# A change to a kernel

A Trainium2 kernel in Tile for eight cores. Each change is traced through the code before it is run; then its result is given, and at the end why.

## The inputs

From the reference program:

~~~python
kernel_name = 'mk_adj_preln_d1_adj_128_044989'
_drawn_inputs = setup_float32
def setup_float32(seed: int = 0):
    np.random.seed(seed)
    _w = jnp.asarray
    def _rec_inputs():
        import jax
        import jax.numpy as jnp
        _gk = jax.random.key(0)
        x = -0.003407 + 1.001 * jax.random.normal(jax.random.fold_in(_gk, 1), (3327, 128), jnp.float32)
        _a = jax.random.bernoulli(jax.random.fold_in(_gk, 2), 0.00240457, (3327, 3327))
        _a = jnp.logical_or(_a, jnp.swapaxes(_a, -1, -2))
        _a = jnp.logical_or(_a, jnp.eye(3327, dtype=bool))
        _af = _a.astype(jnp.float32)
        _af = _af * jax.random.uniform(jax.random.fold_in(_gk, 3), (3327, 3327), jnp.float32, 0.05, 5.06092)
        adj = _af
        return x, adj
    x, adj = _rec_inputs()
    def _L0_gnn_setup():
        import jax, jax.numpy as jnp
        import numpy as np
        N = 1024
        D = 128
        H = 8
        key = jax.random.key(0)
        ks = jax.random.split(key, 7)
        s = (D * H) ** (-0.5)
        return {'x': jax.random.normal(ks[0], (N, D), dtype=jnp.float32), 'spatial_encoding': jax.random.normal(ks[1], (N, N), dtype=jnp.float32), 'edge_encoding': jax.random.normal(ks[2], (N, N), dtype=jnp.float32), 'Wq': jax.random.normal(ks[3], (D * H, D), dtype=jnp.float32) * s, 'Wk': jax.random.normal(ks[4], (D * H, D), dtype=jnp.float32) * s, 'Wv': jax.random.normal(ks[5], (D * H, D), dtype=jnp.float32) * s, 'Wo': jax.random.normal(ks[6], (D, D * H), dtype=jnp.float32) * s}
    _L0_gnn_all = _L0_gnn_setup()
    _L0_gnn_in = {k: v for k, v in _L0_gnn_all.items() if k in ('Wq', 'Wk', 'Wv', 'Wo', )}
    del _L0_gnn_all
    return {
        "x": x,
        "adj": adj,
        "L0_gnn_Wq": _L0_gnn_in["Wq"],
        "L0_gnn_Wk": _L0_gnn_in["Wk"],
        "L0_gnn_Wv": _L0_gnn_in["Wv"],
        "L0_gnn_Wo": _L0_gnn_in["Wo"],
    }
def setup_float32(seed=0):
    import zlib
    import numpy as np
    out = dict(_drawn_inputs(seed))
    spreads = {}
    factors = {'L0_gnn_Wq': 8.0, 'L0_gnn_Wk': 8.0}
    for name, (base, spread) in spreads.items():
        noise = np.random.default_rng([zlib.crc32(name.encode()), seed]).standard_normal(out[name].shape)
        drawn = base * np.exp(spread * noise) if base else spread * noise
        out[name] = jnp.asarray(drawn.astype(out[name].dtype))
    for name, factor in factors.items():
        out[name] = (out[name] * factor).astype(out[name].dtype)
    return out
def setup_inputs():
    return {k: jnp.asarray(v).astype(jnp.bfloat16) for k, v in setup_float32(0).items()}
~~~

## The kernel

This version passes the check below. Parts that the changes do not touch are left out, as marked.

~~~python
import concourse.bass as bass
import concourse.tile as tile
from concourse import mybir
BF = mybir.dt.bfloat16
F32 = mybir.dt.float32
ACTF = mybir.ActivationFunctionType
ALU = mybir.AluOpType
AX = mybir.AxisListType
N = 3327
NP = 3328
D = 128
NB = 26
GN = 4
NQ = NP // GN
J = NQ // 104
CH = 416
NCH = NQ // CH
HL = 64
NQUAD = HL // 4
RT = 13
EB = 11
LIMIT = 60.0
HS = N * 8
TILE = 131072
SEGS = [(4 * q * HS // TILE, min(RT, (4 * (q + 1) * HS + 519) // TILE + 1)) for q in range(NQUAD)]
SCALE = 128.0 ** -0.5
def input_shard_spec():
    return {}
def kernel(tc, ins, outs):
    nc = tc.nc
# ... lines 31 to 33 left out
    def geo(eng):
        pid = eng.partition_id()
        return pid // 4, pid % 4
    hg_s, ng_s = geo(nc.sync)
    hg_g, ng_g = geo(nc.gpsimd)
    from contextlib import ExitStack
    PE, ACT, DVE = mybir.EngineType.PE, mybir.EngineType.Activation, mybir.EngineType.DVE
    with ExitStack() as st0:
        cp = st0.enter_context(tc.sbuf_pool(name="const", bufs=1))
        dp = st0.enter_context(tc.tile_pool(name="dram", bufs=1, space=bass.MemoryType.DRAM))
        st = st0.enter_context(ExitStack())
        ps = st.enter_context(tc.psum_pool(name="ps", bufs=1))
        wp = st.enter_context(tc.sbuf_pool(name="work", bufs=2))
        ap_ = st.enter_context(tc.sbuf_pool(name="apool", bufs=3))
        st_adj = ExitStack()
        adjp = st_adj.enter_context(tc.sbuf_pool(name="adjp", bufs=5))
        ms = st0.enter_context(ExitStack())
        ms.enter_context(tc.manual_schedule(
            engines={PE, ACT, DVE, mybir.EngineType.Pool, mybir.EngineType.SP}))
        def sc_tile(shape, dt):
            return ps.tile(shape, dt, tag="sc", bufs=2, name="sc")
        def misc_tile(shape, dt):
            return ps.tile(shape, dt, tag="misc", bufs=1, name="misc")
        def a_tile():
            return ap_.tile([128, 12, CH], BF, tag="A", name="A")
        seg = [{c: dp.tile([(t1 - t0) * TILE + 40960], BF, name="seg%d%s" % (i, c)) for c in "qkv"}
               for i, (t0, t1) in enumerate(SEGS)]
        full = {c: dp.tile([RT * TILE + 40960], BF, name="full" + c) for c in "qkv"}
        oflat = dp.tile([(RT + 1) * TILE], BF, name="oflat")
        mtab = dp.tile([4], F32, name="mtab")
        xs = cp.tile([128, RT, D], BF, name="xs")
        xsrc = x[bass.ds(hg_s * 1663, RT * 128), :].rearrange("(t p) d -> p t d", p=128)
        wts = {}
        def load_w(c, w):
            wn = wp.tile([128, 8, D], BF, name="wn", bufs=4)
            nc.sync.dma_start(wn[:], w[:, :].rearrange("(p t) d -> p t d", p=128))
            wts[c] = wn
        def load_adj(j, an, pad=-30000.0, fill=False, eng=nc.gpsimd):
            r0 = ng_s * NQ + j
            eng.memset(an[0:104, N:NP], pad)
            if j < J - 1:
                nc.sync.dma_start(an[0:104, 0:N], adj[bass.ds(r0, 104, 8), :])
            else:
                nc.sync.dma_start(an[0:96, 0:N], adj[bass.ds(r0, 96, 8), :])
                nc.sync.dma_start(an[96:103, 0:N], adj[bass.ds(r0 + 96 * 8, 7, 8), :])
                nc.sync.dma_start(an[103:104, 0:N], adj[bass.ds((ng_s * 3327 + 2) // 4 + 831, 1), :])
            if fill:
                nc.sync.dma_start(an[104:112, 0:N], adj[0:8, :])
                nc.sync.dma_start(an[104:112, N:NP], adj[0:8, 0:1])
            return an
        def ad_tile(shape):
            return adjp.tile(shape, BF, tag="ad", name="ad")
# ... lines 86 to 88 left out
        identb = cp.tile([128, 128], BF, name="identb")
        identf = cp.tile([128, 128], F32, name="identf")
        nc.gpsimd.memset(identf[:], 0.0)
        nc.gpsimd.affine_select(out=identf[:], in_=identf[:], compare_op=ALU.not_equal, fill=1.0,
                                base=0, pattern=[[-1, 128]], channel_multiplier=1)
        eps = cp.tile([128, 1], F32, name="eps")
        nc.vector.memset(eps[:], 1e-5)
        nc.vector.tensor_copy(identb[:], identf[:])
        an_pro = [a_tile()[:].rearrange("p a b -> p (a b)") for j in range(3)]
        an_pro.append(wp.tile([128, NB, 128], BF, name="KT")[:].rearrange("p a b -> p (a b)"))
        load_adj(0, an_pro[0])
        load_w("v", Wv)
        load_adj(1, an_pro[1])
        load_adj(2, an_pro[2], fill=True)
        Kp = cp.tile([128, NB, 4, 32], BF, name="Kp")
        Qp = cp.tile([112, J, 4, 32], BF, name="Qp")
        Vp = [cp.tile([128, NB, 4, 32], BF, name="Vp%d" % i) for i in range(2)]
        nc.gpsimd.memset(Kp[:], 0.0)
        nc.gpsimd.memset(Qp[:], 0.0)
        nc.gpsimd.memset(Vp[0][:], 0.0)
        nc.gpsimd.memset(Vp[0][:, :, :, 8:9], 1.0)
        mv = cp.tile([128, RT, 2], F32, name="mv")
        rstd = cp.tile([128, RT, 1], F32, name="rstd")
        hT = cp.tile([128, RT * 128], BF, name="hT")
        def ln_stat(t):
            s6 = wp.tile([128, 6], F32, name="s6")
            nc.vector.bn_stats(s6[:], xs[:, t, :])
            nc.vector.bn_aggr(mv[:, t, :], s6[:])
        def ln_rstd(t0, t1):
            sd = wp.tile([128, RT, 1], F32, name="sd")
            nc.scalar.activation(sd[:, t0:t1, :], mv[:, t0:t1, 1:2], ACTF.Sqrt, bias=eps[:])
            nc.vector.reciprocal(rstd[:, t0:t1, :], sd[:, t0:t1, :])
        def ln_apply(t, h):
            nc.vector.tensor_scalar(h, xs[:, t, :], mv[:, t, 0:1], rstd[:, t, :], ALU.subtract, ALU.mult)
        WT = {}
        side = [0]
        def side_tile(shape, dt):
            side[0] += 1
            return misc_tile(shape, dt) if side[0] % 2 else ps.tile(shape, dt, tag="av", bufs=1, name="avp")
        def prep_w(c):
            pt = side_tile([128, 1024], BF)
            for t in range(8):
                nc.tensor.transpose(pt[:, t * 128:(t + 1) * 128], wts[c][:, t, :], identb[:])
            wt = cp.tile([128, 8, 128], BF, name="WT" + c)
            nc.vector.tensor_copy(wt[:], pt[:].rearrange("d (t p) -> d t p", t=8))
            WT[c] = wt[:].rearrange("d t p -> d p t")
        def store_rows(t, c, sb, which):
            for i, (t0, t1) in enumerate(SEGS):
                if t0 <= t < t1 and i in which:
                    nc.sync.dma_start(seg[i][c][(t - t0) * TILE:(t - t0 + 1) * TILE]
                                      .rearrange("(p f) -> p f", p=128), sb[:])
        def store_full(t, c, sb):
            nc.sync.dma_start(full[c][t * TILE:(t + 1) * TILE].rearrange("(p f) -> p f", p=128), sb[:])
        qk2 = {c: cp.tile([128, 128, 1], F32, name="max2" + c) for c in "qk"}
        for c in "qk":
            nc.gpsimd.memset(qk2[c][:], 0.0)
        def norms(c, sb):
            n2 = wp.tile([128, 128, 1], F32, name="n2", bufs=4)
            for u in range(2):
                sq = wp.tile([128, 64, 8], F32, name="sq", bufs=1)
                v = sb[:, u * 512:(u + 1) * 512].rearrange("p (n c) -> p n c", c=8)
                nc.gpsimd.tensor_tensor(sq[:], v, v, ALU.mult)
                for w in (4, 2):
                    nc.gpsimd.tensor_tensor(sq[:, :, 0:w], sq[:, :, 0:w], sq[:, :, w:2 * w], ALU.add)
                nc.gpsimd.tensor_tensor(n2[:, u * 64:(u + 1) * 64, :], sq[:, :, 0:1], sq[:, :, 1:2], ALU.add)
            return lambda: nc.vector.tensor_tensor(qk2[c][:], qk2[c][:], n2[:], ALU.max)
        def flush_upds():
            for upd in upds:
                upd()
            upds.clear()
            yield "free"
        def project(t, c):
            sb = wp.tile([128, 1024], BF, name="pj", bufs=3)
            for u in range(2):
                pp = misc_tile([128, 512], F32)
                nc.tensor.matmul(pp[:], hT[:, t * 128:(t + 1) * 128], WT[c][:, u * 64:(u + 1) * 64, :],
                                 start=True, stop=True)
                yield "dve"
                nc.vector.tensor_copy(sb[:, u * 512:(u + 1) * 512], pp[:])
                if u == 0:
                    yield "pe"
            store_rows(t, c, sb, range(NQUAD))
            store_full(t, c, sb)
            proj_done.add((t, c))
            if c in "qk":
                upds.append(norms(c, sb))
        proj_done = set((0, c) for c in "kqv")
        def project0(c):
            sb = wp.tile([128, 8, D], BF, name="wn", bufs=4)[:].rearrange("p t d -> p (t d)")
            for u in range(2):
                pp = side_tile([128, 512], F32)
                nc.tensor.matmul(pp[:], hT[:, 0:128], WT[c][:, u * 64:(u + 1) * 64, :], start=True, stop=True)
                (nc.vector.tensor_copy if u == 0 else nc.scalar.copy)(sb[:, u * 512:(u + 1) * 512], pp[:])
            store_rows(0, c, sb, [0])
            return sb
        def store0_rest(c):
            store_rows(0, c, sb0[c], range(1, NQUAD))
        def heads_view(t, base, rows, parts):
            return (t[bass.ds(base, 4 * HS)].rearrange("(a r) -> a r", a=4)[:, 0:rows * 8]
                    .rearrange("a (p f) -> p a f", p=parts))
        class Prep:
            def __init__(self, q):
                self.q = q
                self.base = hg_s * 512 + (4 * q * HS - SEGS[q][0] * TILE)
                self.KT = wp.tile([128, NB, 128], BF, name="KT")
                self.QT = wp.tile([128, J, 112], BF, name="QT")
                self.kn = wp.tile([128, 4, 208], BF, name="kn")
                self.vn = wp.tile([128, 4, 208], BF, name="vn")
                self.qn = wp.tile([104, 4, J * 8], BF, name="qn")
                self.vp = Vp[q % 2]
            def load_kv(self, c, dst):
                for a in range(4):
                    nc.sync.dma_start(dst[:, a, :], seg[self.q][c][bass.ds(self.base + a * HS, NP * 8)]
                                      .rearrange("(p f) -> p f", p=128))
            def load_k(self):
                self.load_kv("k", self.kn)
            def load_q(self):
                nc.sync.dma_start(self.qn[:], heads_view(seg[self.q]["q"], self.base + ng_s * (NQ * 8), NQ, 104))
            def load_v(self):
                self.load_kv("v", self.vn)
            def pads(self):
                nc.gpsimd.tensor_copy(Kp[:, :, :, 0:8], self.kn[:].rearrange("p a (b c) -> p b a c", c=8))
                nc.gpsimd.tensor_copy(Qp[0:104, :, :, 0:8], self.qn[:].rearrange("p a (b c) -> p b a c", c=8))
            def transposes(self):
                nc.sync.dma_start_transpose(self.KT[:], Kp[:].rearrange("p b a c -> p (b a c)"))
                nc.sync.dma_start_transpose(self.QT[:], Qp[:].rearrange("p b a c -> p (b a c)"))
            def transposes_pe(self):
                pt = sc_tile([128, 3, 1024], BF)
                for b in range(24):
                    nc.tensor.transpose(pt[:, b // 8, (b % 8) * 128:(b % 8 + 1) * 128],
                                        Kp[:, b].rearrange("p a c -> p (a c)"), identb[:])
                for g in range(3):
                    nc.vector.tensor_copy(self.KT[:, 8 * g:8 * g + 8, :],
                                          pt[:, g, :].rearrange("p (b k) -> p b k", k=128))
                pt = sc_tile([128, 2, 1024], BF)
                for b in range(24, NB):
                    nc.tensor.transpose(pt[:, 0, (b - 24) * 128:(b - 23) * 128],
                                        Kp[:, b].rearrange("p a c -> p (a c)"), identb[:])
                for j in range(J):
                    nc.tensor.transpose(pt[:, 1, j * 112:(j + 1) * 112],
                                        Qp[:, j].rearrange("p a c -> p (a c)"), identb[0:112, 0:112])
                nc.vector.tensor_copy(self.QT[:], pt[:, 1, 0:J * 112].rearrange("p (j q) -> p j q", q=112))
                nc.vector.tensor_copy(self.KT[:, 24:NB, :], pt[:, 0, 0:256].rearrange("p (b k) -> p b k", k=128))
            def pad_v(self):
                nc.gpsimd.tensor_copy(self.vp[:, :, :, 0:8], self.vn[:].rearrange("p a (b c) -> p b a c", c=8))
        def quad_prep(q):
            p = Prep(q)
            p.load_k()
            p.load_q()
            p.load_v()
            p.pads()
            p.transposes()
            p.pad_v()
            return p.KT, p.QT, p.vp
        E = cp.tile([128, NB, NQ], BF, name="E")
        def early_perm(j):
            anp = ad_tile([112, NB, 128])
            r = 104 if j < 2 else 112
            nc.vector.tensor_copy(anp[0:r], an_pro[j][0:r, 0:NP].rearrange("p (m b) -> p b m", b=NB))
            return anp
        def early_E(j, anp):
            pt = sc_tile([128, 3, 1024], BF)
            for b in range(NB):
                nc.tensor.transpose(pt[:, b // 9, (b % 9) * 104:(b % 9 + 1) * 104], anp[0:104, b, :],
                                    identb[0:104, 0:104])
            for g in range(3):
                nb = min(9, NB - 9 * g)
                nc.scalar.activation(E[:, 9 * g:9 * g + nb, j * 104:(j + 1) * 104],
                                     pt[:, g, 0:nb * 104].rearrange("p (b q) -> p b q", b=nb),
                                     ACTF.Exp, scale=2.0)
        def late_load(j):
            an = load_adj(j, ad_tile([112, NP]), fill=True, eng=nc.vector)
            yield
            anp = ad_tile([112, NB, 128])
            nc.vector.tensor_copy(anp[:], an[:].rearrange("p (m b) -> p b m", b=NB))
            et_load(j, anp)
        def et_load(j, anp):
            ets[j] = ad_tile([128, NB, 112])
            nc.sync.dma_start_transpose(ets[j][:], anp[:].rearrange("p b m -> p (b m)"))
        def late_exp(j, g):
            nb = min(9, NB - g)
            nc.scalar.activation(E[:, g:g + nb, j * 104:(j + 1) * 104], ets[j][:, g:g + nb, 0:104],
                                 ACTF.Exp, scale=2.0)
        late = {2: [lambda: next(lgen[4], 0)], 6: [lambda: next(lgen[5], 0)], 7: [lambda: next(lgen[6])],
                15: [lambda: next(lgen[6], 0), lambda: next(lgen[7])], 22: [lambda: next(lgen[7], 0)]}
        for j, i0 in ((3, 1), (4, 13), (5, 17), (6, 23), (7, 31)):
            for n in range(3):
                late.setdefault(i0 + n, []).append(lambda j=j, n=n: late_exp(j, 9 * n))
        h01 = wp.tile([128, 2, D], BF, name="h01", bufs=1)
        ln_stat(0)
        ln_stat(1)
        ln_rstd(0, 2)
        for t in range(2):
            ln_apply(t, h01[:, t, :])
        pt0 = sc_tile([128, 256], BF)
        for t in range(2):
            nc.tensor.transpose(pt0[:, t * 128:(t + 1) * 128], h01[:, t, :], identb[:])
        nc.vector.tensor_scalar_max(hT[:, 0:256], pt0[:], 0.0)
        prep_w("k")
        prep_w("q")
        sb0 = {"k": project0("k")}
        sb0["q"] = project0("q")
        load_adj(3, an_pro[3], fill=True)
        anp0 = early_perm(0)
        p0 = Prep(0)
        p0.load_k()
        p0.load_q()
        early_E(0, anp0)
        anp1 = early_perm(1)
        anp2 = early_perm(2)
        prep_w("v")
        early_E(1, anp1)
        ets = {}
        et_load(2, anp2)
        anp3 = early_perm(3)
        sb0["v"] = project0("v")
        p0.pads()
        et_load(3, anp3)
        p0.load_v()
        p0.transposes_pe()
        upds = [norms(c, sb0[c]) for c in "qk"]
        for g in range(0, NB, 9):
            late_exp(2, g)
        p0.pad_v()
        prepped = p0.KT, p0.QT, p0.vp
        lgen = {j: late_load(j) for j in range(4, J)}
        next(lgen[4])
        next(lgen[5])
        zt = cp.tile([128, 256], BF, name="zt")
        nc.vector.memset(zt[:], 0.0)
# ... lines 319 to 327 left out
        wo_n = wp.tile([128, 8, 128], BF, name="wn", bufs=4)
        nc.sync.dma_start(wo_n[:], Wo[:, :].rearrange("p (t k) -> p t k", t=8))
        m4 = cp.tile([1, 4], F32, name="m4")
        nc.gpsimd.memset(m4[:], 1.0)
        nc.gpsimd.memset(m4[:, 3:4], 0.0)
        qmask = cp.tile([104, J], F32, name="qmask")
        nc.gpsimd.memset(qmask[:], 1.0)
        def setup_rest():
            nc.gpsimd.dma_start(mtab[:].rearrange("(o f) -> o f", o=1), m4[:])
            nc.gpsimd.dma_start(qmask[103:104, J - 1:J], mtab[bass.ds(ng_g, 1)].rearrange("(o f) -> o f", o=1))
            for t in range(RT + 1):
                nc.gpsimd.dma_start(oflat[t * TILE:(t + 1) * TILE].rearrange("(p r f) -> p r f", p=128, f=256),
                                    zt[:].unsqueeze(1).broadcast_to([128, 4, 256]))
                yield
            for c in "qkv":
                store_full(0, c, sb0[c])
                yield
        def prep_wo():
            pt = misc_tile([128, 1024], BF)
            for t in range(8):
                nc.tensor.transpose(pt[:, t * 128:(t + 1) * 128], wo_n[:, t, :], identb[:])
                if t % 4 == 3:
                    yield "pe" if t == 3 else "dve"
            nc.vector.tensor_copy(WTo[:], pt[:].rearrange("p (t d) -> p t d", t=8))
        WTo = cp.tile([128, 8, 128], BF, name="WTo")
        ysend = cp.tile([128, EB * 128 + 8], BF, name="ysend")
        ylast = cp.tile([128, RT - EB, 128], BF, name="ylast")
        groups = []
        for q in range(NQUAD):
            for c in range(NCH):
                for m0 in range(0, NB, 3):
                    nm = min(3, NB - m0)
                    for g0 in range(0, 4 * nm, 3):
                        groups.append((q, c, m0, nm, g0, min(3, 4 * nm - g0)))
        osbs = {}
        stored = set()
        ydone = set()
        tail = every11 = None
        def finish_unit(q, c, avp):
            avs = wp.tile([128, CH], F32, name="avs")
            nc.vector.tensor_copy(avs[:], avp[:])
            yield "pe"
            pt = misc_tile([104, 4, 128], F32)
            for s in range(2):
                nc.tensor.transpose(pt[:, s, :], avs[:, s * 104:(s + 1) * 104], identf[:])
            yield "pe"
            for s in range(2, 4):
                nc.tensor.transpose(pt[:, s, :], avs[:, s * 104:(s + 1) * 104], identf[:])
            yield "dve"
            osb = osbs[q]
            pv = pt[:].rearrange("p s (a c) -> p s a c", a=4)
            rec = wp.tile([104, 4, 4, 1], F32, name="rec")
            nc.vector.reciprocal(rec[:], pv[:, :, :, 8:9])
            nc.vector.tensor_tensor(rec[:], rec[:],
                                    qmask[:, 4 * c:4 * c + 4].unsqueeze(2).unsqueeze(3).broadcast_to([104, 4, 4, 1]),
                                    ALU.mult)
            nc.vector.tensor_tensor(osb[:, :, 4 * c:4 * c + 4, :].rearrange("p a j c -> p j a c"),
                                    pv[:, :, :, 0:8], rec[:].broadcast_to([104, 4, 4, 8]), ALU.mult)
            if c == NCH - 1:
                eng, hg, ng = (nc.sync, hg_s, ng_s) if q >= NQUAD - 2 else (nc.gpsimd, hg_g, ng_g)
                eng.dma_start(heads_view(oflat, hg * 512 + 4 * q * HS + ng * (NQ * 8), NQ, 104),
                              osb[:].rearrange("p a j c -> p a (j c)"))
                stored.add(q)
        def proj_out(k, last=False):
            OT = wp.tile([128, 8, 128], BF, name="OT")
            src = oflat[k * TILE:(k + 1) * TILE].rearrange("(p f) -> p f", p=128)
            if last:
                O = wp.tile([128, 1024], BF, name="O", bufs=1)
                nc.sync.dma_start(O[:], src)
                yield "wait"
                yield "pe"
                pt = misc_tile([128, 1024], BF)
                for t in range(8):
                    nc.tensor.transpose(pt[:, t * 128:(t + 1) * 128], O[:, t * 128:(t + 1) * 128], identb[:])
                    if t == 3:
                        yield "pe"
                yield "dve"
                nc.vector.tensor_copy(OT[:], pt[:].rearrange("p (t r) -> p t r", t=8))
            else:
                nc.sync.dma_start_transpose(OT[:], src)
                yield "wait"
            yield "pe"
            py = misc_tile([128, 128], F32)
            for t in range(8):
                nc.tensor.matmul(py[:], OT[:, t, :], WTo[:, t, :], start=(t == 0), stop=(t == 7))
                if t == 3:
                    yield "pe"
            yield "dve"
            nc.vector.tensor_copy(ysend[:, k * 128:(k + 1) * 128] if k < EB else ylast[:, k - EB, :], py[:])
            ydone.add(k)
        def hT_rest():
# ... lines 419 to 424 left out
            hall = wp.tile([128, RT - 2, D], BF, name="hall", bufs=1)
# ... lines 426 to 433 left out
        amax = cp.tile([128, 4 * J], F32, name="amax")
        nc.gpsimd.memset(amax[:], 0.0)
        ftab = dp.tile([384], F32, name="ftab")
        nc.gpsimd.memset(ysend[:, EB * 128:], 0.0)
        def adj_stat(j):
            an = load_adj(j, ad_tile([112, NP]), pad=0.0)
            yield "wait"
            for n in range(4):
                yield "slow"
                nc.vector.tensor_reduce(amax[0:104, 4 * j + n:4 * j + n + 1], an[0:104, 832 * n:832 * (n + 1)],
                                        AX.X, ALU.max, apply_absolute_value=True)
        def make_flag():
            st3 = cp.tile([128, 3], F32, name="st3")
# ... lines 447 to 451 left out
            row = wp.tile([128, 64, 8], F32, name="sq", bufs=1)[0:1].rearrange("o a b -> o (a b)")[:, 0:384]
            nc.gpsimd.dma_start(row, ftab[:].rearrange("(o f) -> o f", o=1))
            yield "wait"
            m3 = cp.tile([1, 3, 1], F32, name="m3")
            nc.vector.tensor_reduce(m3[:, :, 0], row.rearrange("o (p f) -> o f p", f=3), AX.X, ALU.max)
            lim = cp.tile([1, 1], F32, name="lim")
# ... lines 458 to 461 left out
            qk = cp.tile([1, 1], F32, name="qk")
# ... lines 463 to 467 left out
        def early_exchange():
            st_adj.close()
            fp = st.enter_context(tc.sbuf_pool(name="fin", bufs=1))
            every = fp.tile([128, 8, EB * 128 + 8], BF, name="every")
            with tc.collective(replica_groups=[list(range(8))], shared_outs=[every[:]], sems=1) as cc:
                (recv,) = cc.sems
                cc.remote_dma_broadcast_einops(every[:], ysend[:], remote_sem=recv, repeat="R p f -> S p R f")
                cc.wait_inc(recv, 16, acquire=[every[:]])
            ev = every[:, :, 0:EB * 128].rearrange("p r (k d) -> p r k d", d=128)
            xr = fp.tile([128, 2, EB, 128], BF, name="xr")
            xb = fp.tile([128, 2, 2, 128], BF, name="xb")
            for hg in range(2):
                r0 = 1663 * hg
                nc.sync.dma_start(xr[:, hg], x[r0:r0 + EB * 128, :].rearrange("(t p) d -> p t d", p=128))
                nc.sync.dma_start(xb[:, hg], x[r0 + EB * 128:r0 + RT * 128, :].rearrange("(t p) d -> p t d", p=128))
            e0 = fp.tile([128, 4, 128], F32, name="acc", bufs=1)[0:1, 0, :]
            nc.gpsimd.tensor_tensor(e0, ev[0:1, 4, 0, :], ev[0:1, 5, 0, :], ALU.add)
            nc.gpsimd.tensor_tensor(e0, e0, ev[0:1, 6, 0, :], ALU.add)
            nc.gpsimd.tensor_tensor(e0, e0, ev[0:1, 7, 0, :], ALU.add)
            e127 = fp.tile([128, 128], F32, name="e127")
            nc.gpsimd.memset(e127[:], 0.0)
            nc.gpsimd.dma_start(e127[127:128, :], e0)
            for hg in range(2):
                for k0 in range(0, EB, 4):
                    kn_ = min(4, EB - k0)
                    acc = fp.tile([128, 4, 128], F32, name="acc", bufs=1)[:, 0:kn_, :]
                    xk = xr[:, hg, k0:k0 + kn_, :]
                    nc.gpsimd.tensor_tensor(acc, xk, ev[:, 4 * hg, k0:k0 + kn_, :], ALU.add)
                    for r in range(1, 4):
                        nc.gpsimd.tensor_tensor(xk if r == 3 else acc, acc, ev[:, 4 * hg + r, k0:k0 + kn_, :], ALU.add)
            x12 = fp.tile([128, 2, 2, 128], F32, name="x12")
            nc.gpsimd.tensor_copy(x12[:], xb[:])
            nc.gpsimd.tensor_tensor(x12[:, 0, 1, :], x12[:, 0, 1, :], e127[:], ALU.add)
            return fp, xr, x12, every
        def swap(k):
            ev2 = tail[0].tile([128, 8, 128], BF, name="every%d" % k)
            with tc.collective(replica_groups=[list(range(8))], shared_outs=[ev2[:]], sems=1) as cc:
                (recv,) = cc.sems
                cc.remote_dma_broadcast_einops(ev2[:], ylast[:, k - EB, :], remote_sem=recv, repeat="R p f -> S p R f")
                cc.wait_inc(recv, 16, acquire=[ev2[:]])
            return ev2
        def sum_tile(k, ev2, bg):
            for hg in range(2):
                if bg:
                    yield "pe"
                pt = (misc_tile([128, 128], F32) if bg or hg else
                      ps.tile([128, 128], F32, tag="av", bufs=1, name="avp"))
                for r in range(4):
                    nc.tensor.matmul(pt[:], identb[:], ev2[:, 4 * hg + r, :], start=(r == 0), stop=(r == 3))
                if bg:
                    yield "dve"
                f2 = wp.tile([128, 128], BF, name="fin2")
                nc.vector.tensor_tensor(f2[:], tail[2][:, hg, k - EB, :], pt[:], ALU.add)
                r0 = 1663 * hg + k * 128
                (nc.scalar if hg and not bg else nc.sync).dma_start(out[r0:r0 + 128, :], f2[:])
            yield "free"
        def early_out(xr):
            nc.sync.dma_start(out[0:EB * 128, :].rearrange("(t p) d -> p t d", p=128), xr[:, 0])
            nc.sync.dma_start(out[1664:1791, :], xr[1:128, 1, 0, :])
            nc.sync.dma_start(out[1791:1663 + EB * 128, :].rearrange("(t p) d -> p t d", p=128), xr[:, 1, 1:])
# ... lines 528 to 534 left out
            def __init__(self, gen, ready=0):
                self.gen, self.need, self.ready = gen, "pe", ready
        def run_one(i, pe_ok, force=False):
            cur = state["cur"]
            if fin and (cur is None or cur.need in ("wait", "free", "slow", "hold")):
                if cur is not None:
                    (waiting if cur.need == "wait" else lane).appendleft(cur)
                cur = state["cur"] = fin.popleft()
            if cur is not None and cur.need == "wait" and cur.ready > i and not force:
                waiting.append(cur)
                cur = state["cur"] = None
            if cur is None:
                if waiting and (waiting[0].ready <= i or force or not lane):
                    cur = waiting.popleft()
                elif lane:
                    cur = lane.popleft()
                else:
                    return
                if not isinstance(cur, Task):
                    cur = Task(cur)
                state["cur"] = cur
            if not force and (i < max(cur.ready, state["gap"]) or (cur.need in ("pe", "slow") and not pe_ok)):
                return
            try:
                prev = cur.need
                cur.need = next(cur.gen)
                if prev == "pe" and cur.need == "dve":
                    cur.need = next(cur.gen)
                    prev = "dve"
                cur.ready = i + (8 if cur.need in ("wait", "hold") else 2 if cur.need == "brief" else 3 if cur.need == "slow" else 1)
            except StopIteration:
                state["cur"] = None
                prev = "dve"
            if prev == "dve":
                state["gap"] = i + 3
        def run_two(i):
            if state["cur2"] is None:
                if not lane2:
                    return
                state["cur2"] = lane2.popleft()
            if i < state["ready2"]:
                return
            try:
                next(state["cur2"])
                state["ready2"] = i + 3
            except StopIteration:
                state["cur2"] = None
        def drain_lane(i, upto=None):
            while (state["cur"] is not None or lane or fin or waiting) and (upto is None or not upto <= proj_done):
                run_one(i, True, True)
        pend_mul, pend_av = deque(), deque()
        done_k = 0
        A = avp = None
        ops = {0: prepped}
        LAG = 5
        def emit_av(q, c, m, Atile, ml, av_t):
            vp = ops[q][2]
            for a in range(4):
                nc.tensor.matmul(av_t[32 * a:32 * a + 32, :], vp[:, m, a, :], Atile[:, 4 * ml + a, :],
                                 start=(m == 0), stop=(m == NB - 1), tile_position=(0, 32 * a))
        def emit_mul(i, args):
            q, c, m, Atile, ml, _ = args
            Am = Atile[:, 4 * ml:4 * ml + 4, :]
            nc.vector.tensor_tensor(Am, Am, E[:, m:m + 1, c * CH:c * CH + CH].broadcast_to([128, 4, CH]), ALU.mult)
            pend_av.append((i, args))
        for i, (q, c, m0, nm, g0, gn) in enumerate(groups):
            if m0 == 0 and g0 == 0:
                avp = ps.tile([128, CH], F32, tag="av", bufs=1, name="avp")
                if c == 0:
                    osbs[q] = wp.tile([104, 4, J, 8], BF, name="osb")
                    if q:
                        lane.append(flush_upds())
                    if q == 0:
                        for cc in "kqv":
                            lane.append(project(1, cc))
                        lane.append(flush_upds())
                    if 0 < q < RT - 2:
                        for cc in "kqv":
                            lane.append(project(q + 2, cc))
                    if 2 <= q < 2 + J:
                        lane.append(adj_stat(q - 2))
                    if q == 12:
                        lane.append(make_flag())
                    if q == 0:
                        lane.append(hT_rest())
                        for cc in "kqv":
                            lane.append(project(2, cc))
                        lane.append(prep_wo())
                        lane2.append(setup_rest())
                elif q + 1 < NQUAD:
                    drain_lane(i, {(t, cc) for t in range(*SEGS[q + 1]) for cc in "kqv"})
                    ops[q + 1] = quad_prep(q + 1)
            while done_k < RT - 1 and (TILE * (done_k + 1) - 1) // (4 * HS) in stored:
                lane.append(proj_out(done_k, q >= NQUAD - 2))
                done_k += 1
            if q == NQUAD - 1 and tail is None and (len(ydone) >= EB or c == 1):
                if c == 1:
                    drain_lane(i)
                tail = early_exchange()
            if q == NQUAD - 1 and tail is not None and every11 is None and EB in ydone:
                every11 = swap(EB)
            if q == NQUAD - 1 and c == 1 and m0 == 21 and g0 == 0:
                lane.append(sum_tile(EB, every11, True))
            if q == NQUAD - 1 and c == 1 and m0 == 18 and g0 == 0:
                early_out(tail[1])
                anyf = cp.tile([1, 1], F32, name="anyf")
                nc.vector.tensor_reduce(anyf[:], tail[3][0:1, :, EB * 128], AX.X, ALU.max)
                anyi = cp.tile([1, 1], mybir.dt.int32, name="anyi")
                nc.vector.tensor_copy(anyi[:], anyf[:])
            if g0 == 0:
                A = a_tile()
            KT, QT, _ = ops[q]
            sc = sc_tile([128, 3, 512], F32)
            for s in range(gn):
                m, a = m0 + (g0 + s) // 4, (g0 + s) % 4
                nc.tensor.matmul(sc[:, s, 0:CH], KT[32 * a:32 * a + 32, m, :],
                                 QT[32 * a:32 * a + 32, 4 * c:4 * c + 4, 0:104], start=True, stop=True)
            nc.scalar.activation(A[:, g0:g0 + gn, :], sc[:, 0:gn, 0:CH], ACTF.Exp, scale=SCALE)
            for f in late.pop(i, []):
                f()
            if i > 42:
                run_two(i)
            had_av = False
            while pend_av and pend_av[0][0] <= i - LAG:
                _, args = pend_av.popleft()
                emit_av(*args)
                had_av = True
                if args[2] == NB - 1:
                    f = finish_unit(args[0], args[1], args[5])
                    next(f)
                    fin.append(Task(f, i + 3))
            run_one(i, not had_av)
            while pend_mul:
                emit_mul(i - 1, pend_mul.popleft())
            for ml in range(nm if i >= len(groups) - 3 else 0):
                b0, b1 = max(g0, 4 * ml), min(g0 + gn, 4 * ml + 4)
                if b0 < b1:
                    m = m0 + ml
                    nc.vector.tensor_tensor(A[:, b0:b1, :], A[:, b0:b1, :],
                                            E[:, m:m + 1, c * CH:c * CH + CH].broadcast_to([128, b1 - b0, CH]),
                                            ALU.mult)
                    if b1 == 4 * ml + 4:
                        pend_av.append((i, (q, c, m, A, ml, avp)))
            for ml in range(nm if i < len(groups) - 3 else 0):
                if g0 <= 4 * ml + 3 < g0 + gn:
                    pend_mul.append((q, c, m0 + ml, A, ml, avp))
        while pend_mul:
            emit_mul(i, pend_mul.popleft())
        while pend_av:
            _, args = pend_av.popleft()
            emit_av(*args)
        drain_lane(i)
        for _ in finish_unit(NQUAD - 1, NCH - 1, avp):
            pass
        while done_k < RT:
            for _ in proj_out(done_k, True):
                pass
            done_k += 1
        every2 = swap(RT - 1)
        for _ in sum_tile(RT - 1, every2, False):
            pass
# ... lines 696 to 698 left out
        with tc.If(unsafe > 0):
            with ExitStack() as fst:
                fs = fst.enter_context(tc.sbuf_pool(name="fsb", bufs=1))
                fps = fst.enter_context(tc.psum_pool(name="fps", bufs=2))
                KT = fs.tile([128, NB, 128], BF, name="fKT")
                QT = fs.tile([128, J, 104], BF, name="fQT")
                vp = Vp[0]
                def turn(dst, srcs):
                    for b0 in range(0, len(srcs), 8):
                        part = srcs[b0:b0 + 8]
                        rows = part[0].shape[0]
                        pt = fps.tile([128, 8, 128], BF, name="ft")
                        for n, sb in enumerate(part):
                            nc.tensor.transpose(pt[:, n, 0:rows], sb, identb[0:rows, 0:rows])
                        nc.vector.tensor_copy(dst[:, b0:b0 + len(part), :], pt[:, 0:len(part), 0:rows])
                with tc.For_i(0, NQUAD, 1) as iq:
                    base = hg_s * 512 + iq * (4 * HS)
                    kn = fs.tile([128, 4, 208], BF, name="fkn")
                    vn = fs.tile([128, 4, 208], BF, name="fvn")
                    qn = fs.tile([104, 4, J * 8], BF, name="fqn")
                    for a in range(4):
                        for c, dst in (("k", kn), ("v", vn)):
                            nc.sync.dma_start(dst[:, a, :], full[c][bass.ds(base + a * HS, NP * 8)]
                                              .rearrange("(p f) -> p f", p=128))
                    nc.sync.dma_start(qn[:], heads_view(full["q"], base + ng_s * (NQ * 8), NQ, 104))
                    nc.vector.tensor_copy(Kp[:, :, :, 0:8], kn[:].rearrange("p a (b c) -> p b a c", c=8))
                    nc.vector.tensor_copy(Qp[0:104, :, :, 0:8], qn[:].rearrange("p a (b c) -> p b a c", c=8))
                    nc.vector.tensor_copy(vp[:, :, :, 0:8], vn[:].rearrange("p a (b c) -> p b a c", c=8))
                    turn(KT, [Kp[:, b].rearrange("p a c -> p (a c)") for b in range(NB)])
                    turn(QT, [Qp[0:104, j].rearrange("p a c -> p (a c)") for j in range(J)])
                    osb = fs.tile([104, 4, J, 8], BF, name="fosb")
                    for j in range(J):
                        an = load_adj(j, fs.tile([112, NP], BF, name="fan"))
                        anp = an[0:104].rearrange("p (m b) -> p b m", b=NB)
                        for a in range(4):
                            S = fs.tile([104, NB, 128], F32, name="fS")
                            for b0 in range(0, NB, 4):
                                n = min(4, NB - b0)
                                pt = fps.tile([104, 4, 128], F32, name="fs")
                                nc.tensor.matmul(pt[:, 0:n, :], QT[32 * a:32 * a + 32, j, :],
                                                 KT[32 * a:32 * a + 32, b0:b0 + n, :], start=True, stop=True)
                                nc.vector.scalar_tensor_tensor(S[:, b0:b0 + n, :], pt[:, 0:n, :], SCALE / 2,
                                                               anp[:, b0:b0 + n, :], ALU.mult, ALU.add)
                            mx = fs.tile([104, 1], F32, name="fmx")
                            nc.vector.tensor_reduce(mx[:], S[:], AX.XY, ALU.max)
                            nc.vector.tensor_scalar(mx[:], mx[:], -2.0, None, ALU.mult)
                            P = fs.tile([104, NB, 128], BF, name="fP")
                            nc.scalar.activation(P[:], S[:], ACTF.Exp, bias=mx[:], scale=2.0)
                            PT = fs.tile([128, NB, 104], BF, name="fPT")
                            turn(PT, [P[:, b, :] for b in range(NB)])
                            po = fps.tile([104, 16], F32, name="fo")
                            for b in range(NB):
                                nc.tensor.matmul(po[:, 0:9], PT[:, b, :], vp[:, b, a, 0:9],
                                                 start=(b == 0), stop=(b == NB - 1))
                            rc = fs.tile([104, 1], F32, name="frc")
# ... lines 754 to 758 left out
                fy = fs.tile([128, RT, 128], BF, name="fy")
                for k in range(RT):
                    O = fs.tile([128, 1024], BF, name="fO")
                    nc.sync.dma_start(O[:], oflat[k * TILE:(k + 1) * TILE].rearrange("(p f) -> p f", p=128))
                    OT = fs.tile([128, 8, 128], BF, name="fOT")
                    turn(OT, [O[:, t * 128:(t + 1) * 128] for t in range(8)])
                    py = fps.tile([128, 128], F32, name="fo")
                    for t in range(8):
                        nc.tensor.matmul(py[:], OT[:, t, :], WTo[:, t, :], start=(t == 0), stop=(t == 7))
                    nc.vector.tensor_copy(fy[:, k, :], py[:])
                fev = fs.tile([128, 8, RT * 128], BF, name="fev")
# ... lines 770 to 775 left out
                ed = fs.tile([1, 4, 128], BF, name="fed")
                nc.sync.dma_start(ed[:], ev[127:128, 0:4, RT - 1, :])
                for hg in range(2):
                    r0 = 1663 * hg
                    xf = fs.tile([128, RT, 128], BF, name="fx")
                    nc.sync.dma_start(xf[:], x[r0:r0 + RT * 128, :].rearrange("(t p) d -> p t d", p=128))
                    acc = fs.tile([128, RT, 128], F32, name="facc")
# ... lines 783 to 788 left out
                    fo = fs.tile([128, RT, 128], BF, name="fout%d" % hg)
# ... lines 790 to 796 left out
~~~

## The check

Each version is built for the chip and then run in the instruction-level simulator with its race detector on. The run must end, and the outputs must be finite and agree with the reference within bounds. A version can fail by a data race, a semaphore race, a deadlock, NaN or inf, wrong values, a read of memory that it has not written, or a refusal by the build. The simulator fills memory that was never written with NaN and refuses most reads of bytes that still belong to an earlier tile. Tile gives a tile its slot at its first write; tiles of one tag take their slots in the order in which the code first writes them, while other ready work may be reordered; a deadlock over slots is found when the kernel is built.

## Change 1, to the kernel above

~~~diff
--- before.py
+++ after.py
@@ -99,7 +99,6 @@
         load_adj(0, an_pro[0])
         load_w("v", Wv)
         load_adj(1, an_pro[1])
-        load_adj(2, an_pro[2], fill=True)
         Kp = cp.tile([128, NB, 4, 32], BF, name="Kp")
         Qp = cp.tile([112, J, 4, 32], BF, name="Qp")
         Vp = [cp.tile([128, NB, 4, 32], BF, name="Vp%d" % i) for i in range(2)]
@@ -121,14 +120,14 @@
         def ln_apply(t, h):
             nc.vector.tensor_scalar(h, xs[:, t, :], mv[:, t, 0:1], rstd[:, t, :], ALU.subtract, ALU.mult)
         WT = {}
-        side = [0]
-        def side_tile(shape, dt):
-            side[0] += 1
-            return misc_tile(shape, dt) if side[0] % 2 else ps.tile(shape, dt, tag="av", bufs=1, name="avp")
-        def prep_w(c):
-            pt = side_tile([128, 1024], BF)
+        def av_tile(shape, dt):
+            return ps.tile(shape, dt, tag="av", bufs=1, name="avp")
+        def turn_w(c, tile_fn):
+            pt = tile_fn([128, 1024], BF)
             for t in range(8):
                 nc.tensor.transpose(pt[:, t * 128:(t + 1) * 128], wts[c][:, t, :], identb[:])
+            return pt
+        def copy_w(c, pt):
             wt = cp.tile([128, 8, 128], BF, name="WT" + c)
             nc.vector.tensor_copy(wt[:], pt[:].rearrange("d (t p) -> d t p", t=8))
             WT[c] = wt[:].rearrange("d t p -> d p t")
@@ -176,10 +175,9 @@
         def project0(c):
             sb = wp.tile([128, 8, D], BF, name="wn", bufs=4)[:].rearrange("p t d -> p (t d)")
             for u in range(2):
-                pp = side_tile([128, 512], F32)
+                pp = (misc_tile if u else av_tile)([128, 512], F32)
                 nc.tensor.matmul(pp[:], hT[:, 0:128], WT[c][:, u * 64:(u + 1) * 64, :], start=True, stop=True)
                 (nc.vector.tensor_copy if u == 0 else nc.scalar.copy)(sb[:, u * 512:(u + 1) * 512], pp[:])
-            store_rows(0, c, sb, [0])
             return sb
         def store0_rest(c):
             store_rows(0, c, sb0[c], range(1, NQUAD))
@@ -212,23 +210,28 @@
             def transposes(self):
                 nc.sync.dma_start_transpose(self.KT[:], Kp[:].rearrange("p b a c -> p (b a c)"))
                 nc.sync.dma_start_transpose(self.QT[:], Qp[:].rearrange("p b a c -> p (b a c)"))
+            def turn_k(self, dst, b0, b1):
+                for b in range(b0, b1):
+                    nc.tensor.transpose(dst[:, (b - b0) * 128:(b - b0 + 1) * 128],
+                                        Kp[:, b].rearrange("p a c -> p (a c)"), identb[:])
+            def copy_k(self, src, b0, b1):
+                nc.vector.tensor_copy(self.KT[:, b0:b1, :],
+                                      src[:, 0:(b1 - b0) * 128].rearrange("p (b k) -> p b k", k=128))
             def transposes_pe(self):
-                pt = sc_tile([128, 3, 1024], BF)
-                for b in range(24):
-                    nc.tensor.transpose(pt[:, b // 8, (b % 8) * 128:(b % 8 + 1) * 128],
-                                        Kp[:, b].rearrange("p a c -> p (a c)"), identb[:])
-                for g in range(3):
-                    nc.vector.tensor_copy(self.KT[:, 8 * g:8 * g + 8, :],
-                                          pt[:, g, :].rearrange("p (b k) -> p b k", k=128))
-                pt = sc_tile([128, 2, 1024], BF)
-                for b in range(24, NB):
-                    nc.tensor.transpose(pt[:, 0, (b - 24) * 128:(b - 23) * 128],
-                                        Kp[:, b].rearrange("p a c -> p (a c)"), identb[:])
+                pt = self.pt = sc_tile([128, 3, 1024], BF)
+                self.turn_k(pt[:, 0], 0, 8)
                 for j in range(J):
                     nc.tensor.transpose(pt[:, 1, j * 112:(j + 1) * 112],
                                         Qp[:, j].rearrange("p a c -> p (a c)"), identb[0:112, 0:112])
+                self.copy_k(pt[:, 0], 0, 8)
                 nc.vector.tensor_copy(self.QT[:], pt[:, 1, 0:J * 112].rearrange("p (j q) -> p j q", q=112))
-                nc.vector.tensor_copy(self.KT[:, 24:NB, :], pt[:, 0, 0:256].rearrange("p (b k) -> p b k", k=128))
+            def transposes_rest(self):
+                self.turn_k(self.pt[:, 2], 24, NB)
+                for b0, tile_fn in ((8, misc_tile), (16, av_tile)):
+                    p2 = tile_fn([128, 1024], BF)
+                    self.turn_k(p2, b0, b0 + 8)
+                    self.copy_k(p2, b0, b0 + 8)
+                self.copy_k(self.pt[:, 2], 24, NB)
             def pad_v(self):
                 nc.gpsimd.tensor_copy(self.vp[:, :, :, 0:8], self.vn[:].rearrange("p a (b c) -> p b a c", c=8))
         def quad_prep(q):
@@ -269,9 +272,9 @@
             nb = min(9, NB - g)
             nc.scalar.activation(E[:, g:g + nb, j * 104:(j + 1) * 104], ets[j][:, g:g + nb, 0:104],
                                  ACTF.Exp, scale=2.0)
-        late = {2: [lambda: next(lgen[4], 0)], 6: [lambda: next(lgen[5], 0)], 7: [lambda: next(lgen[6])],
+        late = {1: [lambda: next(lgen[4], 0)], 6: [lambda: next(lgen[5], 0)], 7: [lambda: next(lgen[6])],
                 15: [lambda: next(lgen[6], 0), lambda: next(lgen[7])], 22: [lambda: next(lgen[7], 0)]}
-        for j, i0 in ((3, 1), (4, 13), (5, 17), (6, 23), (7, 31)):
+        for j, i0 in ((2, 1), (3, 5), (4, 13), (5, 17), (6, 23), (7, 31)):
             for n in range(3):
                 late.setdefault(i0 + n, []).append(lambda j=j, n=n: late_exp(j, 9 * n))
         h01 = wp.tile([128, 2, D], BF, name="h01", bufs=1)
@@ -280,35 +283,40 @@
         ln_rstd(0, 2)
         for t in range(2):
             ln_apply(t, h01[:, t, :])
+        ptk = turn_w("k", misc_tile)
         pt0 = sc_tile([128, 256], BF)
         for t in range(2):
             nc.tensor.transpose(pt0[:, t * 128:(t + 1) * 128], h01[:, t, :], identb[:])
+        copy_w("k", ptk)
         nc.vector.tensor_scalar_max(hT[:, 0:256], pt0[:], 0.0)
-        prep_w("k")
-        prep_w("q")
+        ptq = turn_w("q", sc_tile)
         sb0 = {"k": project0("k")}
+        store_rows(0, "k", sb0["k"], [0])
+        copy_w("q", ptq)
         sb0["q"] = project0("q")
-        load_adj(3, an_pro[3], fill=True)
-        anp0 = early_perm(0)
+        store_rows(0, "q", sb0["q"], [0])
+        load_adj(2, an_pro[2], fill=True)
         p0 = Prep(0)
         p0.load_k()
         p0.load_q()
+        copy_w("v", turn_w("v", sc_tile))
+        sb0["v"] = project0("v")
+        store_rows(0, "v", sb0["v"], [0])
+        load_adj(3, an_pro[3], fill=True)
+        anp0 = early_perm(0)
         early_E(0, anp0)
         anp1 = early_perm(1)
+        early_E(1, anp1)
         anp2 = early_perm(2)
-        prep_w("v")
-        early_E(1, anp1)
         ets = {}
         et_load(2, anp2)
+        p0.load_v()
+        p0.pads()
+        p0.transposes_pe()
         anp3 = early_perm(3)
-        sb0["v"] = project0("v")
-        p0.pads()
         et_load(3, anp3)
-        p0.load_v()
-        p0.transposes_pe()
+        p0.transposes_rest()
         upds = [norms(c, sb0[c]) for c in "qk"]
-        for g in range(0, NB, 9):
-            late_exp(2, g)
         p0.pad_v()
         prepped = p0.KT, p0.QT, p0.vp
         lgen = {j: late_load(j) for j in range(4, J)}
@@ -633,7 +641,7 @@
                 tail = early_exchange()
             if q == NQUAD - 1 and tail is not None and every11 is None and EB in ydone:
                 every11 = swap(EB)
-            if q == NQUAD - 1 and c == 1 and m0 == 21 and g0 == 0:
+            if q == NQUAD - 1 and c == 1 and m0 == 15 and g0 == 0:
                 lane.append(sum_tile(EB, every11, True))
             if q == NQUAD - 1 and c == 1 and m0 == 18 and g0 == 0:
                 early_out(tail[1])
@@ -655,7 +663,7 @@
             if i > 42:
                 run_two(i)
             had_av = False
-            while pend_av and pend_av[0][0] <= i - LAG:
+            while pend_av and pend_av[0][0] <= i - (LAG + 2 if i < 35 else LAG):
                 _, args = pend_av.popleft()
                 emit_av(*args)
                 had_av = True
@@ -683,9 +691,9 @@
         while pend_av:
             _, args = pend_av.popleft()
             emit_av(*args)
-        drain_lane(i)
         for _ in finish_unit(NQUAD - 1, NCH - 1, avp):
             pass
+        drain_lane(i)
         while done_k < RT:
             for _ in proj_out(done_k, True):
                 pass
~~~

### Trace

1. The diff, hunk by hunk.
 - `load_adj(2, an_pro[2])` leaves its early place (tag "A", third slot).
 - `prep_w` splits into `turn_w` and `copy_w`; `side_tile` goes and `av_tile` comes (tags "misc", "av", "sc").
 - `project0` uses "av" then "misc", and its store moves to the callers.
 - `transposes_pe` splits, with part in `transposes_rest`, through `self.pt` and the "misc" and "av" banks.
 - `late` moves `lgen[4]` from 2 to 1, adds j=2 at 1 to 3, and moves j=3 from 1 to 5 (tile `E`, tag "ad").
 - The prologue is reordered, and the `late_exp(2, g)` loop before the main loop goes.
 - `sum_tile(EB...)` starts at m0 15. The AV lag is 7 while i < 35. The last `finish_unit` precedes `drain_lane`.

2. PSUM in the prologue. "sc" has two slots of three banks; "misc" and "av" have one bank each, which makes eight. "misc" goes ptk, then `project0` u=1 of k, q and v, then `p2` for blocks 8 to 15. Each is read by DVE or ACT before the next is first written: `copy_w("k", ptk)` precedes `project0("k")`, and `nc.scalar.copy` reads the u=1 tiles. "av" goes u=0 of k, q, v, then blocks 16 to 23, then `avp`, each with its read first. "sc" goes pt0, ptq, the v weights, two `early_E` tiles, `self.pt`; pt0 is read by `tensor_scalar_max` before the third needs its slot. No wait points backwards on one queue.

3. Weights and names. `wts["k"]` and `wts["q"]` must come from lines left out. Tag "wn" has four slots: three weights, then sb0 k in the fourth. sb0 q needs the first weight, whose transposes are issued earlier; sb0 v needs the next. `WT[c]` is assigned in `copy_w`, before each `project0(c)`. `hT[:, 0:128]` is written before `project0("k")`.

4. `Prep(0)`. `SEGS[0]` ends at (106464 + 519)//131072 + 1 = 1, so tile 0 alone feeds quad 0. The k and q stores precede `load_k` and `load_q`; the v store precedes `load_v`. `pads` reads kn and qn after their loads. KT blocks are 0 to 7, 8 to 15, 16 to 23 and 24 to 25: all 26. QT uses 8 × 112 = 896 of 1024 columns. `an_pro[3]` and `p0.KT` hold the two "KT" slots, first written in that order. This closes.

5. Tag "ad", five slots. First writes: anp0, anp1, anp2, ets2, anp3, ets3 (anp0's slot), an4 (anp1's), an5 (anp2's), then at i=1 anp4, the ninth, which can take anp3's slot. The reads of ets2 are now `late_exp(2, ...)` at i=1, 2, 3, issued after anp4's copy. Does DVE block on ACT in a cycle?

6. At i=0 `run_one` issues the first `project(1, "k")` matmul and its DVE copy, and sets gap = 3. Nothing else goes through it until i=3, after that trip's scores and `late` calls. PE scores for i=1 to 3 and their exps need only "sc" slots released by ACT and by DVE work before the loop. A is already allocated. The `late_exp(2, ...)` calls write E blocks 0–8, 9–17, 18–25; the DVE muls queued behind anp4 read only m=0 and 1 before i=4, and the first `late_exp` precedes them. So ACT reaches i=3: no cycle. At i=6 anp5 (eleventh) does not need ets3's slot, which ACT frees at i=7: ets3, an5, anp4 and ets4 hold at most four of the five. PE's matmul at i=6 needs the "misc" copy from i=3, which is ahead of anp5, so this too advances.

7. Is E complete before the muls read it? `emit_mul` reads `E[:, m:m + 1, c * CH:c * CH + CH]`. For c=0 that is columns 0 to 415, which are j = 0, 1, 2 and 3 at 104 columns each. Columns 312 to 415 belong to j=3.

8. Writers of those columns: `early_E` covers j=0 and 1; `late_exp(2, ...)` runs at i=1, 2, 3; `late_exp(3, 0)` is now at i=5, with g=9 at i=6 and g=18 at i=7. No other printed line writes E for j=3.

9. The reads, by hand. Group i=0 has g0=0, gn=3 and holds heads 0 to 2, so `g0 <= 4 * ml + 3 < g0 + gn` is false for ml=0. Group i=1 has g0=3 and covers 3 to 5, so m=0 is appended. In trip i=2, `emit_mul(1, ...)` issues the product over `E[:, 0:1, 0:416]`. m=1 is appended at i=2 and issued at i=3; m=2 is appended at i=3 and issued at i=4. All three come before the first `late_exp(3, 0)` at i=5. Previously that call was at i=1, ahead of the mul of i=2.

10. Could a dependency hold the mul back? Dependencies follow program order, so a read traced at i=2 and a write traced at i=5 become a write that waits for the read. The exp for j=3 is therefore held until the stale products are done. The larger `LAG` delays only `emit_av`, not `emit_mul`.

11. What do the products read? E is one const-pool tile with bufs=1, partly written, so its slot exists and belongs to no earlier tile. Bytes for m=0 to 2, columns 312 to 415, were never written, so they hold the NaN fill. `Am` becomes NaN there for all four heads, and `emit_av` multiplies it into `avp` columns 312 to 415. From m=3 on (group i=5, mul at i=6) E is ready, but accumulation in PSUM keeps the NaN. `finish_unit` then divides NaN by NaN; `osb` carries it to `oflat` and `out`.

12. Remaining places. Later exps, j=4 to 7, finish by i=33; c=1 begins at i=35, so they are in time. `every11` must be set by m0 15 of the last chunk; tile 11 needs quad 14 stored, which falls early in quad 15, and 55 trips follow. At the end, the task left in the lane is at most `sum_tile`, whose "misc" tile is written and read within one step, so moving `finish_unit` ahead splits no held tile. hT_rest and make_flag are partly left out and decide nothing here.

13. Forecast. The fault on every schedule is the early read of E for j=3 by the first three muls: ordered, so no race, and no cycle precedes it. It is a read of bytes not yet written, and since the simulator fills them with NaN, it should show as NaN in the products and the output. A report as an unwritten read is the nearest alternative.

Verdict before the run: it produces NaN or inf (chance of passing: 4 in 100).

### Result

The version read memory that it had not written, or went out of bounds.

~~~text
concourse.bass_interp.WorkerFailure: Worker process crashed during simulation: 1 (exit code 1), 2 (exit code 1), 3 (exit code 1), 4 (exit code 1), 5 (exit code 1), 6 (exit code 1), 7 (exit code 1), 8 (exit code 1)
Worker 1 raised RuntimeError: Attempt to read data for sbuf tensor E_210 (id: 26) accessed memory that's partially uninitialized
(The other workers' errors are in this exception's `raised`, and on stderr.)
~~~

## Why change 1 failed

Another version passed the same check. Against the failing version:

~~~diff
--- before.py
+++ after.py
@@ -672,8 +672,8 @@
                     next(f)
                     fin.append(Task(f, i + 3))
             run_one(i, not had_av)
-            while pend_mul:
-                emit_mul(i - 1, pend_mul.popleft())
+            while pend_mul and i > 5:
+                emit_mul(*pend_mul.popleft())
             for ml in range(nm if i >= len(groups) - 3 else 0):
                 b0, b1 = max(g0, 4 * ml), min(g0 + gn, 4 * ml + 4)
                 if b0 < b1:
@@ -685,9 +685,9 @@
                         pend_av.append((i, (q, c, m, A, ml, avp)))
             for ml in range(nm if i < len(groups) - 3 else 0):
                 if g0 <= 4 * ml + 3 < g0 + gn:
-                    pend_mul.append((q, c, m0 + ml, A, ml, avp))
+                    pend_mul.append((i, (q, c, m0 + ml, A, ml, avp)))
         while pend_mul:
-            emit_mul(i, pend_mul.popleft())
+            emit_mul(*pend_mul.popleft())
         while pend_av:
             _, args = pend_av.popleft()
             emit_av(*args)
~~~

The rule, from the code and the message: an instruction such as this multiply may read only bytes already written, and Tile orders accesses to the same bytes in the order the code issues them. For c=0, `emit_mul` reads `E[:, m:m + 1, c * CH:c * CH + CH]`, columns 0 to 415, which are four blocks of 104. Columns 312 to 415 belong to j=3, and in the printed lines only `late_exp(3, ...)` writes them. The change `((2, 1), (3, 5), ...)` moves that call from trip 1 to trip 5.

m=0 is queued at i=1 and multiplied at i=2; m=1 and m=2 follow at i=3 and i=4. All three precede the first j=3 exp. The message names `E_210` as partially uninitialized but no instruction, so the mul of i=2 is the likely reader. The kernel before the change issues `late_exp(3, 0)` at i=1, ahead of the mul of i=2.

The repair holds products with `while pend_mul and i > 5`; at i=6 the four waiting ones, m=0 to 3, are issued after the i=5 exp, which covers blocks 0 to 8. Storing `(i, ...)` keeps each product's own trip for the AV lag. This cures the order rather than silencing the check. A run on a chip would be wrong too (not run): the multiply would use whatever those bytes hold.

The trace in hindsight. The cause was right, but the form was not: step 13 says "it should show as NaN in the products and the output"; the simulator refused the read of `E` itself, which the step named only as "the nearest alternative". Step 11's NaN path to `out` was therefore never reached.

Steps 7 to 9 decided it, and their trips and columns recount correctly.

Step 12 is false in "55 trips follow": 55 trips separate the start of quad 15 from m0 15, but quad 14's `finish_unit` starts only about trip 4, so at most 51 remain after its store.

Steps 3 and 5 assume that left-out lines add nothing to tags "wn" and "ad" beyond the k and q weights. The result settles the E read and, since a deadlock over slots is found when the kernel is built and this version reached the simulator, the slots too.

To carry over. When a producer call is moved to a later trip of an unrolled loop, list which columns each consumer slice covers and compare the producer's new trip with the first trip that reads any of them.
